# A change to a kernel

A Trainium2 kernel in Tile for eight cores. Each change is traced through the code before it is run; then its result is given, and at the end why.

## The inputs

From the reference program:

~~~python
kernel_name = 'mk_hybrid_d1_jaxref_r8_c20243'
~~~

The reference program's inputs, by name, type and shape, before any split over the cores:

~~~text
L0_attn_a_x: bfloat16 [4, 512, 256]
L0_attn_a_w_qkv: bfloat16 [256, 768]
L0_attn_a_w_out: bfloat16 [256, 256]
L0_attn_a_ln_scale: bfloat16 [16]
L0_attn_a_ln_bias: bfloat16 [16]
L0_attn_b_Wq: bfloat16 [256, 256]
L0_attn_b_Wk: bfloat16 [256, 256]
L0_attn_b_Wv: bfloat16 [256, 256]
L0_attn_b_Wo: bfloat16 [256, 256]
L0_ffn_router_w: bfloat16 [32, 256]
L0_ffn_expert_bias: bfloat16 [32]
L0_ffn_gate_w: bfloat16 [32, 128, 256]
L0_ffn_up_w: bfloat16 [32, 128, 256]
L0_ffn_down_w: bfloat16 [32, 256, 128]
L0_ffn_shared_gate_w: bfloat16 [128, 256]
L0_ffn_shared_up_w: bfloat16 [128, 256]
L0_ffn_shared_down_w: bfloat16 [256, 128]
~~~

## The kernel

This version passes the check below. Lines that stand in the diff are not repeated here, as marked.

~~~python
import numpy as np
import ml_dtypes
import concourse.bass as bass
from concourse import mybir
F32 = mybir.dt.float32
F32R = mybir.dt.float32r
BF = mybir.dt.bfloat16
F16 = mybir.dt.float16
ALU = mybir.AluOpType
AF = mybir.ActivationFunctionType
AX = mybir.AxisListType
LAG = 6
WARM = 8
SHIFT = 42.0
def input_shard_spec():
    return {"L0_attn_a_x": (("core_a", "core_b"), None, None)}
def _tables():
    t = {}
    inv = 1.0 / 10000.0 ** (np.arange(0, 16, 2, dtype=np.float64) / 16)
    dd = np.arange(128) % 16
    def table(tok):
        ang = inv[dd % 8][:, None] * tok[None, :]
        return np.concatenate([np.cos(ang), np.sin(ang) * np.where(dd < 8, 1.0, -1.0)[:, None]], 1).astype(np.float32)
    tok = np.zeros(512)
    r = np.arange(64)
    for kt in range(4):
        tok[kt * 128:kt * 128 + 64] = 2 * (64 * kt + r)
        tok[kt * 128 + 64:kt * 128 + 128] = 2 * (64 * kt + r) + 1
    t["csk"] = table(tok)
    q = np.zeros((2, 128, 576), np.float32)
    for c in range(2):
        q[c, :, :512] = table(2.0 * np.arange(256) + c)
        p = np.arange(128)[:, None]
        i = np.arange(64)[None, :]
        q[c, :, 512:] = np.where(p < 64, p <= i, (p - 64) <= i - 1 + c)
    t["csq"] = q
    blk = np.kron(np.eye(8), np.ones((16, 16)))
    C = np.eye(128) - blk / 16
    P = np.zeros((128, 128))
    for r_ in range(128):
        P[r_, r_ ^ 8] = 1
    con = np.zeros((128, 640), np.float32)
    con[:, 0:128] = C.T
    con[:, 128:256] = (C @ P).T
    con[:, 256:384] = blk / 16
    con[:, 384:512] = np.eye(128)
    for m in range(128):
        con[32 * (m // 32) + 16, 512 + m] = 1
    t["con"] = con
    cb = np.zeros((128, 512 + 128 + 512 + 256 + 1), np.float32)
    cb[:, 0:128] = np.eye(128)
    cb[:, 128:256] = np.eye(128) - 1.0 / 256
    cb[:, 256:384] = -1.0 / 256
    cb[:, 384:512] = 1.0
    o = 640
    for half in range(2):
        for s in range(4):
            for d in range(16):
                cb[64 * half + 16 * s + d, o + 256 * half + 32 * s + d] = 1
                cb[64 * half + 16 * s + d, o + 256 * half + 128 + 32 * s + 16 + d] = 1
    o = 1152
    for half in range(2):
        for s in range(4):
            for d in range(16):
                cb[64 * half + 16 * s + d, o + 128 * half + 32 * s + d] = 1
                cb[64 * half + 16 * s + d, o + 128 * half + 32 * s + 16 + d] = 1
    cb[:, 1408] = -((np.arange(128) % 32) >= 16).astype(np.float32)
    t["cb"] = cb.astype(ml_dtypes.bfloat16)
    rep = np.zeros((16, 128), np.float32)
    for m in range(128):
        rep[m % 16, m] = 1
    t["rep"] = rep.astype(ml_dtypes.bfloat16)
    return t
def kernel(tc, ins, outs):
    nc = tc.nc
    T = _tables()
    D = {k: nc.inline_tensor(v, name="c_" + k) for k, v in T.items()}
# ... lines 78 to 95 stand in the diff
    pd_cm, pdt = phase("pd")
    p2_cm, p2 = phase("p2")
    pa_cm, pa = phase("pa")
    cb = sb.tile([128, 512], BF, name="cb")
    A.dma_start(out=cb[:], in_=D["cb"][:, 0:512])
    wqkv = pa.tile([128, 2, 768], BF, name="wqkv")
    A.dma_start(out=wqkv[:], in_=ins["L0_attn_a_w_qkv"][:, :].rearrange("(c p) n -> p c n", p=128))
    A.preload_act_table_set(EXPSET)
    xk = pa.tile([128, 4, 256], BF, name="xk")
    xv = x[0].rearrange("(k r two) d -> two r k d", r=64, two=2)
    SY.dma_start(out=xk[0:64], in_=xv[0])
    SY.dma_start(out=xk[64:128], in_=xv[1])
    xo = sb.tile([128, 2, 256], BF, name="xo")
    xov = x[0].rearrange("(t p two) d -> two p t d", p=128, two=2)
    csk = pa.tile([128, 1024], F32, name="csk")
    SY.dma_start(out=csk[:], in_=D["csk"][:, :])
    SY.dma_start(out=xo[:], in_=xov[bass.ds(c, 1)].rearrange("o r k d -> (o r) k d"))
    con = sb.tile([128, 640], F32, name="con")
    SY.dma_start(out=con[:], in_=D["con"][:, :])
    csq = sb.tile([128, 576], F32, name="csq")
    SY.dma_start(out=csq[:], in_=D["csq"][bass.ds(c, 1)].rearrange("o p n -> (o p) n"))
    mk = csq[:, 512:576]
    cbs = sb.tile([128, 897], BF, name="cbs")
    SY.dma_start(out=cbs[:], in_=D["cb"][:, 512:1409])
    rep = sb.tile([16, 128], BF, name="rep")
    SY.dma_start(out=rep[:], in_=D["rep"][:, :])
    lnsb = sb.tile([16, 2], BF, name="lnsb")
    SY.dma_start(out=lnsb[:, 0:1], in_=ins["L0_attn_a_ln_scale"][:].rearrange("(p o) -> p o", o=1))
    SY.dma_start(out=lnsb[:, 1:2], in_=ins["L0_attn_a_ln_bias"][:].rearrange("(p o) -> p o", o=1))
    ebias = sb.tile([128, 32], BF, name="ebias")
    woA = pdt.tile([128, 4, 256], BF, name="woA")
    G.memset(woA[:], 0.0)
    wov = ins["L0_attn_a_w_out"][:, :].rearrange("(q s d) n -> s d q n", s=4, d=16)
    sd4 = cbs[:, 128:640]
    sd2 = cbs[:, 640:896]
    identb = cb[:, 0:128]
    ident = con[:, 384:512]
    sel = con[:, 512:640]
    sel4 = con[:, 512:640:32]
    def tr(name, src, shape, pool=None):
# ... lines 136 to 149 stand in the diff
    wkT = tr("wkT", ins["L0_attn_b_Wk"][:, :], [128, 2, 256])
    wvT = tr("wvT", ins["L0_attn_b_Wv"][:, :], [128, 2, 256])
    woT = tr("woT", ins["L0_attn_b_Wo"][:, :], [128, 2, 256])
    eps = sb.tile([128, 1], F32, name="eps")
    V.memset(eps[:], 1e-5)
    zb = sb.tile([128, 512], BF, name="zb")
    V.memset(zb[:], 0.0)
    shift = sb.tile([128, 1], F32, name="shift")
    V.memset(shift[:], -SHIFT)
    o16 = sb.tile([128, 64], F32, name="o16")
    V.memset(o16[:], 1.0)
    wu = med()
    for i in range(11):
        PE.matmul(wu[:], zb[:, 0:128], zb[:], start=True, stop=True)
    Vz = pdt.tile([128, 4, 4, 16, 32], F32R, name="Vz")
    for k in range(4):
        G.memset(Vz[:, k].bitcast(F32), 0.0)
    for k in range(4):
        for q in range(4):
            G.tensor_copy(out=Vz[:, k, q, 0:16:5, 16:32], in_=o16[:].rearrange("p (s d) -> p s d", d=16))
    st = pa.tile([128, 6, 6], F32, name="st")
    mv = pa.tile([128, 6, 2], F32, name="mv")
    ev = pa.tile([128, 6], F32, name="ev")
    evD = pa.tile([128, 6, 128], BF, name="evD")
    def stats(ks, src):
        for j, k in enumerate(ks):
            V.bn_stats(out=st[:, k], in_=src[:, j])
        for k in ks:
            V.bn_aggr(out=mv[:, k], in_=st[:, k])
        V.tensor_scalar(out=ev[:, ks[0]:ks[-1] + 1], in0=mv[:, ks[0]:ks[-1] + 1, 1], scalar1=1e-5, scalar2=1e-5, op0=ALU.add, op1=ALU.mult)
        for k in ks:
# ... lines 181 to 205 stand in the diff
    A.copy(xTq[:], tq[:, 0:512].rearrange("p (c n) -> p c n", c=2))
    Cr = sb.tile([128, 384], F32R, name="Cr")
    V.tensor_copy(out=Cr[:], in_=con[:, 0:384])
    lsb = sb.tile([128, 2], F32, name="lsb")
    K2 = sb.tile([128, 4, 512], F16, name="K2")
    Qh = sb.tile([128, 4, 256], F16, name="Qh")
    Ql = sb.tile([128, 4, 256], F16, name="Ql")
    W2 = [(whi, 0), (whi, 1), (wlo, 0), (wlo, 1)]
# ... lines 214 to 220 stand in the diff
                    PE.matmul(a[:, 256 * g:256 * g + 256], w[:, ch, 128 * g:128 * g + 128], xTq[:, ch], start=n == 0, stop=n == 3)
        else:
            g = int(kind[1])
            for n, (w, ch) in enumerate(W2):
                PE.matmul(a[:, 0:512], w[:, ch, 256 + 128 * g:384 + 128 * g], xT[:, ch], start=n == 0, stop=n == 3)
    def rope(kind):
        a = aps[kind]
        t1 = pa.tile([128, 512], F32R, name="t1", tag="t1", bufs=3)
        t2 = pa.tile([128, 512], F32R, name="t2", tag="t2", bufs=3)
        for i, t in enumerate((t1, t2)):
            if kind == "q":
                tb = csq[:, 256 * i:256 * i + 256].unsqueeze(1).to_broadcast([128, 2, 256])
# ... lines 233 to 243 stand in the diff
        if kind == "q":
            for g in range(2):
                for k in range(2):
                    PE.matmul(var[:, 256 * g + 128 * k:256 * g + 128 * k + 128], ones, evD[:, 4 + k], start=False, stop=(g == 1 and k == 1))
        else:
            for k in range(4):
                PE.matmul(var[:, 128 * k:128 * k + 128], ones, evD[:, k], start=False, stop=k == 3)
    def rstd(kind):
        lnt = pa.tile([128, 512], F32, name="lnt", tag="lnt", bufs=3)
# ... lines 253 to 259 stand in the diff
        zh = p2.tile([128, 512], F16, name="zh", tag="zh", bufs=3)
        zl = p2.tile([128, 512], F16, name="zl", tag="zl", bufs=3)
        A.activation(out=zh[:], in_=z[:], func=AF.Identity, bias=lsb[:, 1:2])
# ... lines 263 to 287 stand in the diff
    stats([4, 5], xo)
    lps = med()
    PE.matmul(lps[:, 0:2], rep[:], lnsb[:], start=True, stop=True)
    V.tensor_copy(out=lsb[:], in_=lps[:, 0:2])
    for kind in KINDS:
        rope(kind)
    square("k0")
    square("q")
    rstd("k0")
    square("k1")
    rstd("q")
    split("k0")
    rstd("k1")
    lnv = pa.tile([128, 4], F32, name="lnv")
# ... lines 302 to 308 stand in the diff
    spread_q(0)
    def rest_of_prep():
        spread_q(1)
        spread_k(1)
        for j in range(2):
            vps = med()
            for k in (2 * j, 2 * j + 1):
                o = 256 * (k % 2)
                for n, (w, ch) in enumerate(W2):
                    PE.matmul(vps[:, o:o + 256], xT[:, ch, 128 * k:128 * k + 128], w[:, ch, 512:768], start=n == 0, stop=n == 3)
            for k in (2 * j, 2 * j + 1):
                o = 256 * (k % 2)
                V.tensor_scalar(out=Vz[:, k, :, 0:16:5, 0:16], in0=vps[:, o:o + 256].rearrange("p (q s d) -> p q s d", s=4, d=16),
                                scalar1=rs4[:, k:k + 1], scalar2=None, op0=ALU.mult)
    woAf = sb.tile([128, 4, 256], F32R, name="woAf")
    G.tensor_copy(out=woAf[:], in_=woA[:])
    rw32 = sb.tile([128, 2, 32], F32, name="rw32")
    G.tensor_copy(out=rw32[:], in_=rwT[:])
    sd32 = sb.tile([128, 256], F32R, name="sd32")
    G.tensor_copy(out=sd32[:], in_=sdT[:, 0])
    d32 = sb.tile([128, 8192], F32R, name="d32")
    for j in range(8):
        G.tensor_copy(out=d32[:, 1024 * j:1024 * j + 1024], in_=dT[:, 0, 1024 * j:1024 * j + 1024])
    Vb = mkB = None
    def attn_core(mode, wo, xin, wk, mid=None, warm=0):
        batches = [("X", 0), ("X", 1), ("Y", 0), ("X", 2), ("X", 3)]
        O = []
        def open_acc(n):
            if not O:
                O.extend([med(), med()])
            for i in range(n):
                PE.matmul(O[i % 2][:], zb[:, 0:128], zb[:], start=True, stop=False, skip_group_check=True)
        def oq(q):
            return O[q % 2][:, 256 * (q // 2):256 * (q // 2) + 256]
        tiles = {}
        def segs(b):
            kind, q = batches[b]
            if kind == "X":
# ... lines 347 to 353 stand in the diff
                    for s in range(4):
                        o = 512 * (s % 2) + off
                        PE.matmul(tiles[b][s // 2][:, o:o + n], K2[32 * s:32 * s + 32, q, 128 * kt:128 * kt + 128],
                                  Qt[32 * s:32 * s + 32, q, 64 * kt:256], start=ps_ == 0, stop=ps_ == 1)
        sm = {}
        def diag(t, kind):
            if kind == "X":
                return [(t[:].rearrange("p (h n) -> p h n", n=256)[:, :, 0:64], 4),
                        (t[:].rearrange("p (h n) -> p h n", n=512)[:, :, 448:512], 2)]
            return [(t[:].rearrange("p (h n) -> p h n", n=128)[:, :, 0:64], 8)]
        def elem(u):
            b = u // 2
            src = tiles[b][u % 2]
            s4 = wk.tile([128, 1024], F32R if mode == "A" else BF, name="s4", tag="s4", bufs=3)
            if mode == "A":
                s2 = wk.tile([128, 1024], F32, name="s2", tag="s2", bufs=3)
                A.activation(out=s2[:], in_=src[:], func=AF.Square)
                for dv, m in diag(s2, batches[b][0]):
                    G.tensor_tensor(out=dv, in0=dv, in1=mk.unsqueeze(1).to_broadcast([128, m, 64]), op=ALU.mult)
                V.tensor_tensor(out=s4[:], in0=s2[:], in1=s2[:], op=ALU.mult)
            else:
                A.activation(out=s4[:], in_=src[:], func=AF.Exp, scale=0.25, bias=shift[:])
                for dv, m in diag(s4, batches[b][0]):
                    V.tensor_tensor(out=dv, in0=dv, in1=mkB[:].unsqueeze(1).to_broadcast([128, m, 64]), op=ALU.min)
            sm[u] = s4
        def av(u):
            b = u // 2
            if mode == "B":
                if u % 2 == 0:
                    return
                for (q, kt, off) in segs(b):
                    n = 256 - 64 * kt
                    for s in range(4):
                        o = 512 * (s % 2) + off
                        PE.matmul(oq(q)[32 * s:32 * s + 32, 64 * kt:256], Vb[:, kt, 4 * q + s], sm[u - 1 + s // 2][:, o:o + n],
                                  start=False, stop=(u == 9 and kt == 3), skip_group_check=True)
                return
            for s in (2 * (u % 2), 2 * (u % 2) + 1):
                for (q, kt, off) in segs(b):
                    n = 256 - 64 * kt
                    o = 512 * (s % 2) + off
                    PE.matmul(oq(q)[:, 64 * kt:256], Vz[:, kt, q, 4 * s:4 * s + 4, :].rearrange("p a b -> p (a b)"),
                              sm[u][:, o:o + n], start=False, stop=(u == 9 and s == 3 and kt == 3), skip_group_check=True)
        oT = wk.tile([128, 4, 256], F32R, name="oT")
        den = wk.tile([128, 4, 8], F32, name="den")
        den3 = wk.tile([128, 256], F32, name="den3")
        rc = wk.tile([128, 4, 8], F32, name="rc")
        osbs, dns = {}, {}
        def post_copy(q):
# ... lines 403 to 409 stand in the diff
            if mode == "B":
                V.tensor_copy(out=den[:, q], in_=dn[:, 0:8])
        def post_norm(q):
            dn = dns[q]
# ... lines 414 to 434 stand in the diff
            if b == 4:
                post_copy(2)
            av(2 * b)
            if b == 3:
                post_den(0)
                post_den(1)
            if b == 4:
                post_den(2)
            av(2 * b + 1)
# ... lines 444 to 455 stand in the diff
            V.tensor_copy(out=den3[:], in_=dn[:, 0:256])
        r3 = wk.tile([128, 256], F32, name="r3")
        xr = sb.tile([128, 2, 256], F32, name="x1", tag="xr", bufs=2)
        for t in range(2):
# ... lines 460 to 473 stand in the diff
            A.activation(out=l_[:, t:t + 1], in_=m_[:, t, 1:2], func=AF.Ln, bias=eps[:])
# ... lines 475 to 482 stand in the diff
        x16 = pf.tile([128, 2, 256], F16, name="x16")
# ... lines 484 to 490 stand in the diff
        def s64(n):
            return pf.tile([128, 2, 32], F32, name=n)
        l = lg[:, 0:64].rearrange("p (t e) -> p t e", e=32)
        ab, e, l1, tt_, rl, sp, sc, se, pn = (s64(n) for n in ("ab", "e", "l1", "tt", "rl", "sp", "sc", "se", "pn"))
        A.activation(out=ab[:], in_=l, func=AF.Abs)
        A.activation(out=e[:], in_=ab[:], func=AF.Exp, scale=-1.0)
        A.activation(out=l1[:], in_=e[:], func=AF.Ln, bias=1.0)
        V.tensor_scalar(out=rl[:], in0=l, scalar1=0.0, scalar2=None, op0=ALU.max)
        V.tensor_scalar(out=tt_[:], in0=e[:], scalar1=-0.5, scalar2=1.0, op0=ALU.mult, op1=ALU.add)
        V.tensor_tensor(out=tt_[:], in0=tt_[:], in1=e[:], op=ALU.mult)
        V.tensor_tensor(out=tt_[:], in0=tt_[:], in1=l1[:], op=ALU.max)
        V.scalar_tensor_tensor(out=sp[:], in0=tt_[:], scalar=1e-12, in1=rl[:], op0=ALU.max, op1=ALU.add)
        A.activation(out=sp[:], in_=sp[:], func=AF.Ln)
        V.tensor_scalar(out=rl[:], in0=l, scalar1=27.6310211, scalar2=0.0, op0=ALU.add, op1=ALU.min)
        V.tensor_tensor(out=sp[:], in0=sp[:], in1=rl[:], op=ALU.add)
        A.activation(out=sc[:], in_=sp[:], func=AF.Exp, scale=0.5)
        V.tensor_tensor(out=se[:], in0=sc[:], in1=ebias[:].unsqueeze(1).to_broadcast([128, 2, 32]), op=ALU.add)
        m8 = pf.tile([128, 2, 8], F32, name="m8")
        sm = pf.tile([128, 2], F32, name="sm")
        for t in range(2):
            V.max(out=m8[:, t], in_=se[:, t])
            V.scalar_tensor_tensor(out=pn[:, t], in0=se[:, t], scalar=m8[:, t, 3:4], in1=sc[:, t], op0=ALU.is_ge, op1=ALU.mult)
        A.preload_act_table_set(SILUSET)
        V.tensor_reduce(out=sm[:], in_=pn[:], axis=AX.X, op=ALU.add)
        V.tensor_scalar(out=sm[:], in0=sm[:], scalar1=1e-20, scalar2=None, op0=ALU.add)
        V.reciprocal(out=sm[:], in_=sm[:])
        for t in range(2):
            V.tensor_scalar(out=pn[:, t], in0=pn[:, t], scalar1=sm[:, t:t + 1], scalar2=None, op0=ALU.mult)
        y = []
# ... lines 520 to 526 stand in the diff
                ws, n = [(gT, uT, 256 * i), (gT, uT, 256 * i + 128)], 512
# ... lines 528 to 538 stand in the diff
            SU[i] = (sg, uc)
        def mul(i):
            sg, uc = SU[i]
            n = 256 if i < 0 else 512
            if i >= 0:
                G.tensor_tensor(out=uc[:], in0=uc[:], in1=pb[i // 4][:, 2 * (i % 4):2 * (i % 4) + 2].rearrange("p a b -> p (a b)"), op=ALU.mult)
            h = pf.tile([128, 512], F32R, name="h", tag="h", bufs=3)
            V.tensor_tensor(out=h[:, 0:n], in0=sg[:, 0:n], in1=uc[:, 0:n], op=ALU.mult)
            Hs[i] = h
        def down(i):
            for j in range(1 if i < 0 else 2):
                rhs = sd32[:] if i < 0 else d32[:, 512 * i + 256 * j:512 * i + 256 * j + 256]
                for t in range(2):
# ... lines 552 to 558 stand in the diff
            V.tensor_copy(out=pT16[:], in_=pT[0:32, 0:256])
            pd = dr.tile([32, 256], F16, name="pd" + nm)
            SY.dma_start(out=pd[:], in_=pT16[:])
            for j in range(4):
                t = pf.tile([128, 8, 256], F16, name=f"pb{j}")
                SY.dma_start(out=t[:], in_=pd[8 * j:8 * j + 8, :].partition_broadcast(128))
                pb.append(t)
            y.extend([med(), med()])
        for i in range(-1, 16 + LAG):
            if i < 16:
                gu(i)
            if i == 15:
                A.preload_act_table_set(EXPSET)
            if i == 1:
                bcast_p()
            if i == 2:
                mul(-1)
                down(-1)
            if i - LAG >= 0:
                mul(i - LAG)
                down(i - LAG)
        xout = sb.tile([128, 2, 256], F32, name="xo" + nm, tag="xr", bufs=2)
        for t in range(2):
            V.tensor_tensor(out=xout[:, t], in0=y[t][:, 0:256], in1=xin[:, t], op=ALU.add)
        return xout
    pa_cm.__exit__(None, None, None)
    cm, wk = phase("wa", reuse_waits="tile")
    x1 = attn_core("A", woAf, xo, wk, rest_of_prep, WARM)
    cm.__exit__(None, None, None)
    p2_cm.__exit__(None, None, None)
    pd_cm.__exit__(None, None, None)
    pw_cm, pw = phase("pw", reuse_waits="tile")
    Vb = pw.tile([128, 4, 16, 32], F16, name="Vb")
    mkB = pw.tile([128, 64], BF, name="mkB")
    G.memset(Vb[:], 1.0)
    cm, pf = phase("f1", reuse_waits="tile")
    x2 = ffn(x1, "f1", pf)
    wq2 = pw.tile([128, 2, 4, 4, 2, 16], BF, name="wq2")
    wk2 = pw.tile([128, 2, 4, 4, 2, 16], BF, name="wk2")
    for w2, w in ((wq2, wqT), (wk2, wkT)):
# ... lines 599 to 609 stand in the diff
    mine = wk.tile([128, 2, 2, 256], BF, name="mine")
    for t in range(2):
        A.copy(mine[:, 0, :, 128 * t:128 * t + 128], tps[t])
        V.tensor_tensor(out=mine[:, 1, :, 128 * t:128 * t + 128], in0=tps[t], in1=mine[:, 0, :, 128 * t:128 * t + 128], op=ALU.subtract)
    every = wk.tile([128, 8, 1024], BF, name="every")
    with tc.collective(replica_groups=[list(range(8))], shared_outs=[every[:]], sems=1) as cc:
        (recv,) = cc.sems
        cc.remote_dma_broadcast_einops(every[:], mine[:].rearrange("p a b c -> p (a b c)"), remote_sem=recv, repeat="R p f -> S p R f")
        cc.wait_inc(recv, 16, acquire=[every[:]])
    xb = wk.tile([128, 4, 4, 2, 64], BF, name="xb")
    V.tensor_copy(out=xb[:, :, :, 0, :], in_=mine[:].rearrange("p a b (k r) -> p (a b) k r", r=64))
    ev8 = every[:].rearrange("p (b o) f -> p b o f", o=2)[:, bass.ds(pid // 2, 1), bass.ds(1 - c, 1), :].rearrange("p b o (a k r) -> p (b o a) k r", k=4, r=64)
# ... lines 622 to 628 stand in the diff
        V.tensor_tensor(out=Ql[:, q], in0=qp[:, 0:256], in1=Qh[:, q], op=ALU.subtract)
    G.tensor_scalar(out=mkB[:], in0=mk, scalar1=3e38, scalar2=None, op0=ALU.mult)
# ... lines 631 to 647 stand in the diff
    cm, pf = phase("f2", reuse_waits="tile")
    x4 = ffn(x3, "f2", pf)
    cm.__exit__(None, None, None)
    cm, pf = phase("fin", reuse_waits="tile")
    yb = pf.tile([128, 512], BF, name="yb")
    V.tensor_copy(out=yb[:], in_=x4[:].rearrange("p a b -> p (a b)"))
    fin = pf.tile([128, 8, 512], BF, name="fin")
    with tc.collective(replica_groups=[list(range(8))], shared_outs=[fin[:]], sems=1) as cc:
        (recv,) = cc.sems
        cc.remote_dma_broadcast_einops(fin[:], yb[:], remote_sem=recv, repeat="R p f -> S p R f")
        cc.wait_inc(recv, 16, acquire=[fin[:]])
    for r in range(8):
        ov = out[r // 2].rearrange("(t p two) d -> two p t d", p=128, two=2)[r % 2]
        SY.dma_start(out=ov, in_=fin[:, r].rearrange("p (t d) -> p t d", d=256))
    cm.__exit__(None, None, None)
~~~

## The check

Each version is built for the chip and then run in the instruction-level simulator with its race detector on. The run must end, and the outputs must be finite and agree with the reference within bounds. A version can fail by a data race, a semaphore race, a deadlock, NaN or inf, wrong values, a read of memory that it has not written, or a refusal by the build. The simulator fills memory that was never written with NaN and refuses most reads of bytes that still belong to an earlier tile. Tile gives a tile its slot at its first write; tiles of one tag take their slots in the order in which the code first writes them, while other ready work may be reordered; a deadlock over slots is found when the kernel is built.

## Change 1, to the kernel above

~~~diff
--- before.py
+++ after.py
@@ -78,18 +78,29 @@
     pid = nc.partition_id()
     with tc.tile_pool(name="sb", bufs=1) as sb, \
             tc.tile_pool(name="dr", bufs=1, space=bass.MemoryType.DRAM) as dr, \
-            tc.tile_pool(name="ps", bufs=3, space=bass.MemoryType.PSUM) as ps, \
-            tc.tile_pool(name="pm", bufs=2, space=bass.MemoryType.PSUM) as pm, \
+            tc.tile_pool(name="ps", bufs=1, space=bass.MemoryType.PSUM) as ps, \
             tc.manual_schedule(engines={mybir.EngineType.Activation, mybir.EngineType.PE}):
-        _body(tc, nc, ins, outs[0], D, ins["L0_attn_a_x"], pid, sb, dr, ps, pm)
-def _body(tc, nc, ins, out, D, x, pid, sb, dr, ps, pm):
+        _body(tc, nc, ins, outs[0], D, ins["L0_attn_a_x"], pid, sb, dr, ps)
+def _body(tc, nc, ins, out, D, x, pid, sb, dr, ps):
     V, A, G, PE, SY = nc.vector, nc.scalar, nc.gpsimd, nc.tensor, nc.sync
     c = pid % 2
     EXPSET, SILUSET = "natural_log_exp_and_others", "silu_and_others"
-    def big(dt=F32):
-        return ps.tile([128, 1024 if dt == F32 else 2048], dt, name="big", tag="big")
+    ring = {"r": 0, "m": 0, "n": 0}
+    def bank(b, n, dt=F32):
+        ring["n"] += 1
+        return ps.tile([128, n * (512 if dt == F32 else 1024)], dt, name="ps%d" % ring["n"], offset=2048 * b)
+    def one(dt=F32):
+        b = ring["r"] % 6
+        ring["r"] += 1
+        return bank(b, 1, dt)
+    def two():
+        ring["r"] += ring["r"] % 2
+        b = ring["r"] % 6
+        ring["r"] += 2
+        return bank(b, 2)
     def med():
-        return pm.tile([128, 512], F32, name="med", tag="med")
+        ring["m"] += 1
+        return bank(6 + ring["m"] % 2, 1)
     def phase(name, **k):
         cm = tc.tile_pool(name=name, bufs=1, **k)
         return cm, cm.__enter__()
@@ -136,14 +147,14 @@
         t = (pool or sb).tile(shape, BF, name=name)
         SY.dma_start_transpose(out=t[:], in_=src)
         return t
+    dT = tr("dT", ins["L0_ffn_down_w"][:, :, :].rearrange("e d i -> (e d) i"), [128, 1, 8192], pdt)
+    SY.dma_start(out=ebias[:], in_=ins["L0_ffn_expert_bias"][:].partition_broadcast(128))
+    for j in range(4):
+        SY.dma_start(out=woA[32 * j:32 * j + 16], in_=wov[j])
     rwT = tr("rwT", ins["L0_ffn_router_w"][:, :], [128, 2, 32])
     sgT = tr("sgT", ins["L0_ffn_shared_gate_w"][:, :], [128, 2, 128])
     suT = tr("suT", ins["L0_ffn_shared_up_w"][:, :], [128, 2, 128])
     sdT = tr("sdT", ins["L0_ffn_shared_down_w"][:, :], [128, 1, 256])
-    SY.dma_start(out=ebias[:], in_=ins["L0_ffn_expert_bias"][:].partition_broadcast(128))
-    for j in range(4):
-        SY.dma_start(out=woA[32 * j:32 * j + 16], in_=wov[j])
-    dT = tr("dT", ins["L0_ffn_down_w"][:, :, :].rearrange("e d i -> (e d) i"), [128, 1, 8192], pdt)
     gT = tr("gT", ins["L0_ffn_gate_w"][:, :, :].rearrange("e i d -> (e i) d"), [128, 2, 4096])
     uT = tr("uT", ins["L0_ffn_up_w"][:, :, :].rearrange("e i d -> (e i) d"), [128, 2, 4096])
     wqT = tr("wqT", ins["L0_attn_b_Wq"][:, :], [128, 2, 256])
@@ -181,25 +192,26 @@
             V.tensor_scalar(out=evD[:, k], in0=identb, scalar1=ev[:, k:k + 1], scalar2=None, op0=ALU.mult)
     whi = p2.tile([128, 2, 768], BF, name="whi")
     wlo = p2.tile([128, 2, 768], BF, name="wlo")
-    def centre(a, b, wc, step):
+    def centre(a, b):
         n = b - a
+        wcs = [one(), one()]
         for ch in range(2):
             for k in range(2):
-                PE.matmul(wc[:, step * ch:step * ch + n], cb[:, 128:256] if k == ch else cb[:, 256:384], wqkv[:, k, a:b], start=k == 0, stop=k == 1)
+                PE.matmul(wcs[ch][:, 0:n], cb[:, 128:256] if k == ch else cb[:, 256:384], wqkv[:, k, a:b], start=k == 0, stop=k == 1)
         for ch in range(2):
-            A.copy(whi[:, ch, a:b], wc[:, step * ch:step * ch + n])
+            A.copy(whi[:, ch, a:b], wcs[ch][:, 0:n])
         for ch in range(2):
-            V.tensor_tensor(out=wlo[:, ch, a:b], in0=wc[:, step * ch:step * ch + n], in1=whi[:, ch, a:b], op=ALU.subtract)
-    centre(0, 512, big(), 512)
+            V.tensor_tensor(out=wlo[:, ch, a:b], in0=wcs[ch][:, 0:n], in1=whi[:, ch, a:b], op=ALU.subtract)
+    centre(0, 512)
     xT = p2.tile([128, 2, 512], BF, name="xT")
-    tp = big(BF)
+    tp = [one(BF), one(BF)]
     for ch in range(2):
         for k in range(4):
-            PE.transpose(out=tp[:, 1024 * ch + 128 * k:1024 * ch + 128 * k + 128], in_=xk[:, k, 128 * ch:128 * ch + 128], identity=identb)
-    V.tensor_copy(out=xT[:, 0], in_=tp[:, 0:512])
-    A.copy(xT[:, 1], tp[:, 1024:1536])
+            PE.transpose(out=tp[ch][:, 128 * k:128 * k + 128], in_=xk[:, k, 128 * ch:128 * ch + 128], identity=identb)
+    V.tensor_copy(out=xT[:, 0], in_=tp[0][:, 0:512])
+    A.copy(xT[:, 1], tp[1][:, 0:512])
     xTq = pa.tile([128, 2, 256], BF, name="xTq")
-    tq = big(BF)
+    tq = one(BF)
     for ch in range(2):
         for k in range(2):
             PE.transpose(out=tq[:, 256 * ch + 128 * k:256 * ch + 128 * k + 128], in_=xo[:, k, 128 * ch:128 * ch + 128], identity=identb)
@@ -214,7 +226,7 @@
     KINDS = ("k0", "q", "k1")
     aps, zs, lns, vrs = {}, {}, {}, {}
     def proj(kind):
-        a = aps[kind] = big()
+        a = aps[kind] = one()
         if kind == "q":
             for g in range(2):
                 for n, (w, ch) in enumerate(W2):
@@ -233,11 +245,12 @@
                 V.tensor_tensor(out=t[:].rearrange("p (g n) -> p g n", g=2), in0=a[:, 0:512].rearrange("p (g n) -> p g n", g=2), in1=tb, op=ALU.mult)
             else:
                 V.tensor_tensor(out=t[:], in0=a[:, 0:512], in1=csk[:, 512 * i:512 * i + 512], op=ALU.mult)
-        PE.matmul(a[:, 512:1024], Cr[:, 0:128], t1[:], start=True, stop=False)
-        PE.matmul(a[:, 512:1024], Cr[:, 128:256], t2[:], start=False, stop=True)
+        a = aps[kind] = one()
+        PE.matmul(a[:], Cr[:, 0:128], t1[:], start=True, stop=False)
+        PE.matmul(a[:], Cr[:, 128:256], t2[:], start=False, stop=True)
     def square(kind):
         sq = pa.tile([128, 512], F32R, name="sq", tag="sq", bufs=3)
-        A.activation(out=sq[:], in_=aps[kind][:, 512:1024], func=AF.Square)
+        A.activation(out=sq[:], in_=aps[kind][:], func=AF.Square)
         var = vrs[kind] = med()
         PE.matmul(var[:], Cr[:, 256:384], sq[:], start=True, stop=False)
         ones = cb[:, 384:512]
@@ -253,7 +266,7 @@
         A.activation(out=lnt[:], in_=vrs[kind][:], func=AF.Ln)
         A.activation(out=lnt[:], in_=lnt[:], func=AF.Exp, scale=-0.5)
         z = p2.tile([128, 512], F32, name="z", tag="z", bufs=2)
-        V.scalar_tensor_tensor(out=z[:], in0=aps[kind][:, 512:1024], scalar=lsb[:, 0:1], in1=lnt[:], op0=ALU.mult, op1=ALU.mult)
+        V.scalar_tensor_tensor(out=z[:], in0=aps[kind][:], scalar=lsb[:, 0:1], in1=lnt[:], op0=ALU.mult, op1=ALU.mult)
         zs[kind] = z
     def split(kind):
         z = zs[kind]
@@ -263,25 +276,26 @@
         V.scalar_tensor_tensor(out=zl[:], in0=z[:], scalar=lsb[:, 1:2], in1=zh[:], op0=ALU.add, op1=ALU.subtract)
         zs[kind] = (zh, zl)
     def spread_q(g):
-        zh, zl = zs["q"]
-        p = big()
-        for half in range(2):
-            sd = sd2[:, 128 * half:128 * half + 128]
-            PE.matmul(p[:, 256 * half:256 * half + 256], sd, zh[:, 256 * g:256 * g + 256], start=True, stop=True)
-        for half in range(2):
-            sd = sd2[:, 128 * half:128 * half + 128]
-            PE.matmul(p[:, 512 + 256 * half:768 + 256 * half], sd, zl[:, 256 * g:256 * g + 256], start=True, stop=True)
-        V.tensor_copy(out=Qh[:, 2 * g:2 * g + 2].rearrange("p a b -> p (a b)"), in_=p[:, 0:512])
-        A.copy(Ql[:, 2 * g:2 * g + 2].rearrange("p a b -> p (a b)"), p[:, 512:1024])
+        for part, dst in ((0, Qh), (1, Ql)):
+            p = one()
+            for half in range(2):
+                PE.matmul(p[:, 256 * half:256 * half + 256], sd2[:, 128 * half:128 * half + 128], zs["q"][part][:, 256 * g:256 * g + 256], start=True, stop=True)
+            o = dst[:, 2 * g:2 * g + 2].rearrange("p a b -> p (a b)")
+            if part:
+                A.copy(o, p[:])
+            else:
+                V.tensor_copy(out=o, in_=p[:])
     def spread_k(g):
         zh, zl = zs["k%d" % g]
-        p = big()
         for half in range(2):
             o = 256 * half
-            PE.matmul(p[:, 512 * half:512 * half + 512], sd4[:, o:o + 128], zh[:], start=True, stop=False)
-            PE.matmul(p[:, 512 * half:512 * half + 512], sd4[:, o + 128:o + 256], zl[:], start=False, stop=True)
-        V.tensor_copy(out=K2[:, 2 * g], in_=p[:, 0:512])
-        A.copy(K2[:, 2 * g + 1], p[:, 512:1024])
+            p = one()
+            PE.matmul(p[:], sd4[:, o:o + 128], zh[:], start=True, stop=False)
+            PE.matmul(p[:], sd4[:, o + 128:o + 256], zl[:], start=False, stop=True)
+            if half:
+                A.copy(K2[:, 2 * g + 1], p[:])
+            else:
+                V.tensor_copy(out=K2[:, 2 * g], in_=p[:])
     for kind in KINDS:
         proj(kind)
     stats([0, 1, 2, 3], xk)
@@ -302,7 +316,7 @@
     rs4 = p2.tile([128, 4], F32, name="rs4")
     A.activation(out=lnv[:], in_=mv[:, 0:4, 1], func=AF.Ln, bias=eps[:])
     A.activation(out=rs4[:], in_=lnv[:], func=AF.Exp, scale=-0.5)
-    centre(512, 768, med(), 256)
+    centre(512, 768)
     split("q")
     spread_k(0)
     split("k1")
@@ -347,7 +361,7 @@
                 return [(q, 0, 0), (q, 1, 256), (q, 3, 448)]
             return [(qq, 2, 128 * qq) for qq in range(4)]
         def s_mm(b):
-            tiles[b] = [big(), big()]
+            tiles[b] = [two(), two()]
             for (q, kt, off) in segs(b):
                 n = 256 - 64 * kt
                 for ps_, Qt in enumerate((Qh, Ql)):
@@ -403,7 +417,7 @@
             osbs[q] = wk.tile([128, 256], F32, name="osb", tag="osb", bufs=3)
             A.copy(osbs[q][:], oq(q))
         def post_den(q):
-            dn = dns[q] = big()
+            dn = dns[q] = one()
             for t in range(2):
                 PE.matmul(dn[:, 4 * t:4 * t + 4], osbs[q][:, 128 * t:128 * t + 128], sel4, start=True, stop=True)
             V.reciprocal(out=rc[:, q], in_=dn[:, 0:8])
@@ -414,21 +428,21 @@
             rx = wk.tile([128, 8, 32], F32, name="rx", tag="rx", bufs=2)
             V.tensor_copy(out=rx[:], in_=rc[:, q].unsqueeze(2).to_broadcast([128, 8, 32]))
             for t in range(2):
-                PE.matmul(dn[:, 512 + 128 * t:640 + 128 * t], rx[:, 4 * t:4 * t + 4].rearrange("p a b -> p (a b)"), ident, start=True, stop=True)
-            V.tensor_tensor(out=oT[:, q], in0=osbs[q][:], in1=dn[:, 512:768], op=ALU.mult)
+                PE.matmul(dn[:, 256 + 128 * t:384 + 128 * t], rx[:, 4 * t:4 * t + 4].rearrange("p a b -> p (a b)"), ident, start=True, stop=True)
+            V.tensor_tensor(out=oT[:, q], in0=osbs[q][:], in1=dn[:, 256:512], op=ALU.mult)
         def outproj(pj, q, ts):
             for t in ts:
-                PE.matmul(pj[:, 512 * t:512 * t + 256], oT[:, q, 128 * t:128 * t + 128], wo[:, q], start=q == 0, stop=q == 3)
+                PE.matmul(pj[t][:, 0:256], oT[:, q, 128 * t:128 * t + 128], wo[:, q], start=q == 0, stop=q == 3)
         s_mm(0)
         if mid is not None:
             mid()
+        s_mm(1)
+        open_acc(2 + warm)
         for b in range(5):
             elem(2 * b)
             elem(2 * b + 1)
-            if b < 4:
-                s_mm(b + 1)
-            if b == 0:
-                open_acc(2 + warm)
+            if b < 3:
+                s_mm(b + 2)
             if b == 3:
                 post_copy(0)
                 post_copy(1)
@@ -444,12 +458,12 @@
             if b == 3:
                 post_norm(0)
                 post_norm(1)
-        pj = big()
+        pj = [one(), one()]
         post_copy(3)
         post_norm(2)
         outproj(pj, 0, (0, 1))
         outproj(pj, 1, (0, 1))
-        dn = big()
+        dn = one()
         PE.matmul(dn[:, 0:256], sel, osbs[3][:], start=True, stop=True)
         outproj(pj, 2, (0, 1))
         if mode == "B":
@@ -460,14 +474,14 @@
             V.reciprocal(out=r3[:, 128 * t:128 * t + 128], in_=dn[:, 128 * t:128 * t + 128])
             V.tensor_tensor(out=oT[:, 3, 128 * t:128 * t + 128], in0=osbs[3][:, 128 * t:128 * t + 128], in1=r3[:, 128 * t:128 * t + 128], op=ALU.mult)
             outproj(pj, 3, (t,))
-            V.tensor_tensor(out=xr[:, t], in0=pj[:, 512 * t:512 * t + 256], in1=xin[:, t], op=ALU.add)
+            V.tensor_tensor(out=xr[:, t], in0=pj[t][:, 0:256], in1=xin[:, t], op=ALU.add)
         return xr
     def layernorm(xin, nm):
         s_ = sb.tile([128, 2, 6], F32, name="st" + nm)
         m_ = sb.tile([128, 2, 2], F32, name="mv" + nm)
         l_ = sb.tile([128, 2], F32, name="l" + nm)
         xn = sb.tile([128, 2, 256], F32, name="xn" + nm, tag="xn")
-        tp = big()
+        tp = [one(), one()]
         for t in range(2):
             V.bn_stats(out=s_[:, t], in_=xin[:, t])
             V.bn_aggr(out=m_[:, t], in_=s_[:, t])
@@ -475,8 +489,8 @@
             A.activation(out=l_[:, t:t + 1], in_=l_[:, t:t + 1], func=AF.Exp, scale=-0.5)
             V.tensor_scalar(out=xn[:, t], in0=xin[:, t], scalar1=m_[:, t, 0:1], scalar2=l_[:, t:t + 1], op0=ALU.subtract, op1=ALU.mult)
             for ch in range(2):
-                PE.transpose(out=tp[:, 512 * t + 128 * ch:512 * t + 128 * ch + 128], in_=xn[:, t, 128 * ch:128 * ch + 128], identity=ident)
-        return [tp[:, 512 * t:512 * t + 256].rearrange("p (c n) -> p c n", n=128) for t in range(2)]
+                PE.transpose(out=tp[t][:, 128 * ch:128 * ch + 128], in_=xn[:, t, 128 * ch:128 * ch + 128], identity=ident)
+        return [tp[t][:, 0:256].rearrange("p (c n) -> p c n", n=128) for t in range(2)]
     def ffn(xin, nm, pf):
         tps = layernorm(xin, nm)
         x32 = pf.tile([128, 2, 256], F32, name="x32")
@@ -484,7 +498,7 @@
         for t in range(2):
             V.tensor_copy(out=x32[:, :, 128 * t:128 * t + 128], in_=tps[t])
             A.copy(x16[:, :, 128 * t:128 * t + 128], x32[:, :, 128 * t:128 * t + 128])
-        lg = med()
+        lg = one()
         for t in range(2):
             for ch in range(2):
                 PE.matmul(lg[:, 32 * t:32 * t + 32], x32[:, ch, 128 * t:128 * t + 128], rw32[:, ch], start=ch == 0, stop=ch == 1)
@@ -520,7 +534,7 @@
         pb = []
         SU, Hs = {}, {}
         def gu(i):
-            P = big()
+            P = [one(), one()]
             if i < 0:
                 ws, n = [(sgT, suT, 0)], 256
             else:
@@ -528,11 +542,11 @@
             for b in range(2):
                 for j, w in enumerate(ws):
                     for ch in range(2):
-                        PE.matmul(P[:, 512 * b + 256 * j:512 * b + 256 * j + 256], w[b][:, ch, w[2]:w[2] + 128], x16[:, ch], start=ch == 0, stop=ch == 1)
+                        PE.matmul(P[b][:, 256 * j:256 * j + 256], w[b][:, ch, w[2]:w[2] + 128], x16[:, ch], start=ch == 0, stop=ch == 1)
             gc = pf.tile([128, 512], F32, name="gc", tag="gc", bufs=2)
-            V.tensor_scalar(out=gc[:, 0:n], in0=P[:, 0:n], scalar1=7.0, scalar2=-7.0, op0=ALU.min, op1=ALU.max)
+            V.tensor_scalar(out=gc[:, 0:n], in0=P[0][:, 0:n], scalar1=7.0, scalar2=-7.0, op0=ALU.min, op1=ALU.max)
             uc = pf.tile([128, 512], F32, name="uc", tag="uc", bufs=LAG + 2)
-            A.copy(uc[:, 0:n], P[:, 512:512 + n])
+            A.copy(uc[:, 0:n], P[1][:, 0:n])
             sg = pf.tile([128, 512], F32, name="sg", tag="sg", bufs=LAG + 2)
             A.activation(out=sg[:, 0:n], in_=gc[:, 0:n], func=AF.Silu)
             V.tensor_scalar(out=uc[:, 0:n], in0=uc[:, 0:n], scalar1=7.0, scalar2=-7.0, op0=ALU.min, op1=ALU.max)
@@ -552,7 +566,7 @@
                     PE.matmul(y[t][:, 0:256], Hs[i][:, 256 * j + 128 * t:256 * j + 128 * t + 128], rhs,
                               start=i < 0, stop=(i == 15 and j == 1))
         def bcast_p():
-            pT = med()
+            pT = one()
             for t in range(2):
                 PE.transpose(out=pT[0:32, 128 * t:128 * t + 128], in_=pn[:, t], identity=ident)
             pT16 = pf.tile([32, 256], F16, name="pT16")
@@ -599,11 +613,12 @@
         for ch in range(2):
             for j in range(2):
                 G.tensor_copy(out=w2[:, ch, :, :, j, :], in_=w[:, ch].rearrange("p (q s d) -> p q s d", s=4, d=16))
-    woq = big()
+    woq = [one(), one()]
     woB = pw.tile([128, 4, 256], F32R, name="woB")
     for q in range(4):
-        PE.matmul(woq[:, 256 * q:256 * q + 256], sd4[:, 256 * (q % 2):128 + 256 * (q % 2)], woT[:, q // 2], start=True, stop=True)
-    V.tensor_copy(out=woB[:].rearrange("p a b -> p (a b)"), in_=woq[:])
+        PE.matmul(woq[q // 2][:, 256 * (q % 2):256 * (q % 2) + 256], sd4[:, 256 * (q % 2):128 + 256 * (q % 2)], woT[:, q // 2], start=True, stop=True)
+    for j in range(2):
+        V.tensor_copy(out=woB[:, 2 * j:2 * j + 2].rearrange("p a b -> p (a b)"), in_=woq[j][:])
     cm.__exit__(None, None, None)
     cm, wk = phase("wb", reuse_waits="tile")
     tps = layernorm(x2, "b")
@@ -622,7 +637,7 @@
     V.tensor_copy(out=xb[:, :, :, 1, :], in_=ev8)
     xbk = xb[:].rearrange("p a k s r -> p a (k s r)")
     for q in range(4):
-        qp = big()
+        qp = one()
         for n in range(4):
             PE.matmul(qp[:, 0:256], wq2[:, n % 2, q].rearrange("p s j d -> p (s j d)"), mine[:, n // 2, n % 2], start=n == 0, stop=n == 3)
         A.copy(Qh[:, q], qp[:, 0:256])
@@ -631,17 +646,20 @@
     nmk = sb.tile([128, 1], F32, name="nmk")
     V.tensor_copy(out=nmk[:], in_=cbs[:, 896:897])
     for q in range(4):
-        kp = big()
+        kp = one()
         for n in range(4):
             PE.matmul(kp[:, 0:512], wk2[:, n % 2, q].rearrange("p s j d -> p (s j d)"), xbk[:, n], start=n == 0, stop=n == 3)
         A.copy(K2[:, q], kp[:, 0:512])
         V.scalar_tensor_tensor(out=K2[:, q], in0=K2[:, q], scalar=nmk[:], in1=kp[:, 0:512], op0=ALU.mult, op1=ALU.add)
-    vp = big()
-    for k in range(4):
-        for n in range(4):
-            PE.matmul(vp[:, 256 * k:256 * k + 256], xbk[:, n, 128 * k:128 * k + 128], wvT[:, n % 2], start=n == 0, stop=n == 3)
-    for k in range(4):
-        V.tensor_copy(out=Vb[:, k, :, 0:16], in_=vp[:, 256 * k:256 * k + 256].rearrange("p (h d) -> p h d", d=16))
+    for j in range(2):
+        vp = one()
+        for k in (2 * j, 2 * j + 1):
+            o = 256 * (k % 2)
+            for n in range(4):
+                PE.matmul(vp[:, o:o + 256], xbk[:, n, 128 * k:128 * k + 128], wvT[:, n % 2], start=n == 0, stop=n == 3)
+        for k in (2 * j, 2 * j + 1):
+            o = 256 * (k % 2)
+            V.tensor_copy(out=Vb[:, k, :, 0:16], in_=vp[:, o:o + 256].rearrange("p (h d) -> p h d", d=16))
     x3 = attn_core("B", woB, x2, wk)
     cm.__exit__(None, None, None)
     pw_cm.__exit__(None, None, None)
~~~

### Trace

1. Hunks, in order.
 - Pools: `ps` (bufs=3, tag "big") and `pm` (bufs=2, tag "med") become one pool with `offset=2048*b`. `one()` and `two()` cycle over banks 0-5, and `med()` alternates banks 6 and 7. Every tile has its own name.
 - DMA order: `dT`, `ebias` and `woA` loads move ahead of `rwT`.
 - `centre`: two one-bank tiles, with the `step` argument gone. `tp` and `tq`: one-bank BF tiles.
 - `proj`: one bank. `rope`: a second bank for the rotated result, rebinding `aps[kind]`. `square` and `rstd` read the whole new tile.
 - `spread_q`, `spread_k`: two `one()` tiles each.
 - `centre(512, 768)`: no `med()`.
 - `s_mm`: two `two()` tiles. `post_den`: `one()`, with the broadcast in columns 256-511.
 - `attn_core`: `s_mm(1)` and `open_acc` move before the loop; the loop issues `s_mm(b + 2)`.
 - `pj`, `dn`, layernorm `tp`, `lg`, `P`, `pT`, `woq`, `qp`, `kp`, `vp`: `one()` tiles, with matching slices.

2. Is the space legal? A bank is 2 KiB per partition and there are 8. `one()` is 512 F32 = 2048 bytes, or 1024 BF = 2048 bytes. `two()` rounds `r` up to even, so b is 0, 2 or 4 and it spans b and b+1. The meds take 6 and 7. The total is 16 KiB, the whole PSUM, with no tile past the end.

3. Are the new slices correct? `P[0]` and `P[1]` hold gate and up at 256*j, and the reads `P[0][:, 0:n]` and `P[1][:, 0:n]` match. `woq[q // 2]` at 256*(q%2) gives q order 0,1 in the first bank and 2,3 in the second, copied to `woB[:, 2*j:2*j+2]`. In `spread_k`, half 0 goes to K2[2g] and half 1 to K2[2g+1], as before. In `post_den`, columns 0-7 and 256-511 fit one bank; each use is `start=True, stop=True`, so cleared has_written bits lose nothing. These data maps hold.

4. What decides a bank now? Previously a "big" tile took any free slot of three. Now the bank is fixed by the call count, so a write to a bank whose tile is still live has to wait for that tile's last reader. The hidden lines add no count: all old `big()` calls must be altered in the diff, and the prep calls are visible in it. Prep by hand, with `r` before each call:
 - `centre(0, 512)`: r 0,1, banks 0,1.
 - `tp`: r 2,3, banks 2,3. `tq`: r 4, bank 4.
 - `proj` k0, q, k1: r 5,6,7, banks 5,0,1.
 - `rope` k0, q, k1: r 8,9,10, banks 2,3,4.
 - `centre(512, 768)`: r 11,12, banks 5,0.
 - `spread_k(0)`: r 13,14, banks 1,2.
 - `spread_q(0)`: r 15,16, banks 3,4. Afterwards r = 17.

5. Does any of those reuses wait on something later? Bank 0 for proj q needs the `whi`/`wlo` copies, issued earlier. Bank 2 for rope k0 needs the `xT` copy. Banks 5 and 0 for the second centre need the rope multiplies. Bank 2 for `spread_k(0)` needs `square("k0")` and the z of `rstd("k0")`, both earlier; banks 3 and 4 need the z of q and k1, earlier as well. Every reader precedes its overwriter, so prep runs through.

6. The meds: `wu` bank 7, `lps` 6, var k0 7, var q 6, var k1 7 (after `rstd("k0")`), vps 6 and 7, then O in 6 and 7. Each last read stands earlier in the code, and O opens only after `mid()`. No cycle arises here.

7. The start of attention A. `s_mm(0)` runs `tiles[b] = [two(), two()]` with r = 17. The first `two()` rounds to 18: 18 % 6 = 0, so `tiles[0][0]` takes banks 0,1, and r = 20. The second takes banks 2,3, and r = 22. Nothing reads these until `elem(0)` and `elem(1)`, which stand in the loop.

8. Next `mid()` is `rest_of_prep`. `spread_q(1)`: r 22,23 give banks 4,5, whose last tiles (rope k1 then `spread_q(0)` in 4, second centre in 5) have earlier readers. `spread_k(1)`: r 24 gives 24 % 6 = 0 and r 25 gives bank 1. Both lie inside `tiles[0][0]`, written and unread. Question: can PE's write to bank 0 be satisfied?

9. The reader of `tiles[0][0]` is `A.activation(out=s2[:], in_=src[:], func=AF.Square)` in `elem(0)`. Activation and PE are named in `tc.manual_schedule(...)`, so their streams follow the code. On Activation, `A.copy(K2[:, 2 * g + 1], p[:])` of `spread_k(1)` stands before that Square, and ScalarE's queue is strict FIFO, as the Trainium skill states on PSUM. That copy needs the half-1 matmuls. On PE these stand behind the half-0 matmuls, and matmuls start in program order. Half 0 needs bank 0 released by `elem(0)`. So the ring is: PE half 0 waits for Square `elem(0)`; Square waits behind the K2 copy; the copy waits for PE half 1; half 1 is itself in bank 1 of the same live tile and behind half 0. It is closed, independent of timing.

10. Does the old order show that the sequence was harmless before? With free slots, two bigs were held by `s_mm(0)` and the third served `spread_q(1)` then `spread_k(1)` in turn, each freed by its copies. The fixed ring gives no such reuse, so the difference is the change's own.

11. Remaining places. `s_mm(1)` at r = 26 takes banks 2,3, then 4,5; banks 2,3 hold `tiles[0][1]`, awaiting `elem(1)`, which does not depend on `s_mm(1)`, so that is only a delay. In the FFN, `gu` uses pairs and each is drained by V and A; `y` stays in 6,7. The moved DMAs write their own tiles; `G.memset(woA[:], 0.0)` still precedes the `woA` loads. In mode B `mid` is None, so `s_mm(0)` is not followed by foreign tiles.

12. Weighing. Data maps and space hold. The fault certain on every schedule is the bank-0 wait in `spread_k(1)`. If overlapping offsets were not ordered by release, the scores would be overwritten while live instead, a less likely reading. The forecast is a deadlock over PSUM slots, expected when the kernel is built.

Verdict before the run: it deadlocks (chance of passing: 5 in 100).

### Result

The version deadlocked.

~~~text
concourse.bass_interp.DeadlockException: Deadlock detected!
Tile ps27_457 (needed by I-458, InstMatmult from kernel.py::293) is waiting for a slot of tag 'offset=0 bytes=2048 bufs=1 align_bytes=32' of pool 'ps' (bufs=1); live tiles on the bytes of that tag's free slots: ps23_423.
If tiles on the same bytes must be live at the same time, give one of them other bytes, for example with offset= or a larger ring window.
Core 0, ins I-459, InstMatmult from kernel.py::294 deadlocked waiting for instruction I-458, InstMatmult from kernel.py::293 to start in instruction I-459
Core 0, ins I-460, InstTensorCopy from kernel.py::298 deadlocked waiting for instruction I-459, InstMatmult from kernel.py::294 to complete in instruction I-460
Core 0, ins I-462, InstMatmult from kernel.py::293 deadlocked waiting for instruction I-459, InstMatmult from kernel.py::294 to start in instruction I-462
Core 0, ins I-463, InstMatmult from kernel.py::294 deadlocked waiting for instruction I-462, InstMatmult from kernel.py::293 to start in instruction I-463
Core 0, ins I-464, InstTensorCopy from kernel.py::296 deadlocked waiting for instruction I-463, InstMatmult from kernel.py::294 to complete in instruction I-464
Core 0, ins I-466, InstMatmult from kernel.py::332 deadlocked waiting for instruction I-463, InstMatmult from kernel.py::294 to start in instruction I-466
Core 0, ins I-467, InstMatmult from kernel.py::332 deadlocked waiting for instruction I-466, InstMatmult from kernel.py::332 to start in instruction I-467
Core 0, ins I-468, InstMatmult from kernel.py::332 deadlocked waiting for instruction I-467, InstMatmult from kernel.py::332 to start in instruction I-468
Core 0, ins I-470, InstMatmult from kernel.py::332 deadlocked waiting for instruction I-469, InstMatmult from concourse/kernel
~~~

## Trying a fix

Steps 8 and 9 found it. `ps27_457` is the half-0 tile of `spread_k(1)` at r = 24, bank 0 (`offset=0`); `ps23_423` is `tiles[0][0]`. I-458 is the matmul that needs the slot, I-459 the one queued behind it, I-460 its copy. The message's last line is cut.

~~~diff
--- before.py
+++ after.py
@@ -434,7 +434,7 @@
             for t in ts:
                 PE.matmul(pj[t][:, 0:256], oT[:, q, 128 * t:128 * t + 128], wo[:, q], start=q == 0, stop=q == 3)
-        s_mm(0)
         if mid is not None:
             mid()
+        s_mm(0)
         s_mm(1)
         open_acc(2 + warm)
~~~

`mid()` now takes r = 17 to 20, banks 5, 0, 1, 2, all with earlier readers. `s_mm(0)` takes banks 4,5 and 0,1; `s_mm(1)` takes 2,3 and again 4,5, waiting only for `elem(0)`, which needs nothing later. r is 30 either way, so later banks stay as traced. Later `s_mm` calls wait for one Square or Exp ahead, whose `s4` slot is freed by an earlier `av`. A hidden second fault in the FFN or mode B is the remaining risk. Chance of passing: 86 in 100.

The patched version passed the check.

The run confirms the reordering; the patched version was not run on a chip. It cures the fault, giving up `s_mm(0)` issued ahead of `mid()`. Two forecast phrases are wrong. "waiting only for `elem(0)`": `s_mm(1)` also waits for the copies out of banks 2 and 3. "whose `s4` slot is freed by an earlier `av`": the Square writes `s2`, whose slot V frees, and the first uses find a fresh slot.

## Why change 1 failed

A new tile on bytes of a live tile waits for that tile's last reader, and that reader must not need, nor on a manually ordered engine stand behind, work that waits for the new tile. The slot wait is the message's; the place of the Square comes from the code. Before the change, `s_mm(0)` held two of the three "big" slots, and the third served the two spreads in turn.

On a chip. The build stops while the instructions are being ordered, so no program exists and nothing reaches a chip.

The trace in hindsight. The forecast was right, by the right cause. Steps 7 to 9 decided it. Step 4 rested on left-out lines ("The hidden lines add no count"), which the tile names in the message bear out, since the printed calls alone reach them. The alternative in step 12, scores "overwritten while live", was a guess; the result settles it, because the builder held the write back for the slot. The delay that step 11 saw at `s_mm(1)` has a counterpart in the patched version, where its second tile takes banks 4 and 5 and waits for `elem(0)`; that is harmless there too.

To carry over. When rotating pool slots become a ring of fixed PSUM banks, count the ring through every call and check that each reused bank's last reader neither needs, nor on a manually ordered engine stands behind, an instruction that waits for the new tile.
